# A change to a kernel

A Trainium2 kernel in raw Bass. Each change is traced through the code before it is run; then its result is given, and at the end why.

## The inputs

From the reference program:

~~~python
kernel_name = 'mk_perceiver_d1_seqx_r4_c825d0'
~~~

The reference program's inputs, by name, type and shape:

~~~text
x: float32 [32, 32, 1024]
ctx_4096: float32 [32, 257, 1024]
L0_xattn_Wq: float32 [1024, 1024]
L0_xattn_Wk: float32 [1024, 256]
L0_xattn_Wv: float32 [1024, 256]
L0_xattn_Wo: float32 [1024, 1024]
L0_attn_eta: float32 [1]
L0_ffn_gate_w: float32 [1024, 8]
L0_ffn_expert_w: float32 [8, 1024, 1024]
~~~

## The kernel

This version passes the check below. Parts that the changes do not touch are left out, as marked.

~~~python
from contextlib import ExitStack
import concourse.bass as bass
from concourse import mybir
ALU = mybir.AluOpType
ACT = mybir.ActivationFunctionType
AXX = mybir.AxisListType.X
F32 = mybir.dt.float32
F32R = mybir.dt.float32r
U32 = mybir.dt.uint32
I32 = mybir.dt.int32
P = 128
B = 32
SQ = 32
SK = 257
D = 1024
KC = D // P
NH, NG, DH = 32, 8, 32
REP = NH // NG
KV = NG * DH
NT = B * SQ // P
BT = P // SQ
SCALE = DH ** -0.5
EPS = 1e-5
E = 8
SKP = SK + 1
PASSES = ((0, 0), (0, 1), (1, 0))
SLOT = KC * D
SLOT_BYTES = 4 * SLOT
HIGH0, HIGH1, LOW0, LOW1, STAGE = (i * SLOT_BYTES for i in range(5))
class Shared:
    def __init__(self, nc, ctx):
        sb = lambda *a: ctx.enter_context(nc.sbuf_tensor(*a))
        sem = lambda n: ctx.enter_context(nc.semaphore(n))
        self.ident = sb("ident", [P, P], F32)
        base = nc.sbuf_base
        sb("shared_map", [P, 4 * SLOT + 4 * D], F32)
        self.at = lambda name, offset, shape, dtype=F32: nc.alloc_sbuf_tensor_at(name, shape, dtype, offset=base + offset)
        self.wkv = [self.at("wkv_" + part, HIGH1 + i * SLOT_BYTES // 2, [P, KC, 2 * KV], F32R) for i, part in enumerate("hl")]
        self.cx = self.at("cx", STAGE, [P, 2, 2, D])
        self.oT = self.at("oT", HIGH0, [P, KC, B * SQ])
        self.wo = [self.at("wo_h", HIGH1, [P, KC, D], F32R), self.at("wo_l", LOW1, [P, KC, D], F32R)]
        self.w = [self.at("w_h", HIGH0, [P, 2 * SLOT], F32R), self.at("w_l", LOW0, [P, 2 * SLOT], F32R)]
        self.y_pos = sb("y_pos", [P, 2 * NT], I32)
        self.wts = sb("wts", [P, 2 * NT], F32)
        self.tiles = sb("tiles", [1, 5, COLS], I32)
        self.banks = [ctx.enter_context(nc.psum_tensor(f"bank{i}", [P, 512], F32)) for i in range(8)]
        self.chunk_loaded = [sem(f"chunk_loaded{c}") for c in range(KC)]
# ... lines 48 to 53 stand in the diff
    for t in range(head):
        step(t, t % 2)
    with eng.Fori(0, pairs) as i:
        step(2 * i + head, head % 2)
        step(2 * i + head + 1, (head + 1) % 2)
    for t in range(head + 2 * pairs, n):
        step(t, t % 2)
def wait_apart(eng, sem, value, passed):
    eng.wait_ge(sem, value)
    if not known(value):
        eng.sem_inc(passed, 1)
def known(t):
    return isinstance(t, int)
class Norm:
    def __init__(self, nc, ctx, name):
        self.stats = ctx.enter_context(nc.sbuf_tensor(name + "_stats", [P, 2, 6], F32))
        self.mean_var = ctx.enter_context(nc.sbuf_tensor(name + "_mean_var", [P, 2], F32))
        self.rstd = ctx.enter_context(nc.sbuf_tensor(name + "_rstd", [P, 1], F32))
        self.var_eps = ctx.enter_context(nc.sbuf_tensor(name + "_var_eps", [P, 1], F32))
        self.minus_half = ctx.enter_context(nc.sbuf_tensor(name + "_minus_half", [P, 1], F32))
        self.eps_added = ctx.enter_context(nc.semaphore(name + "_eps_added"))
        self.passed = ctx.enter_context(nc.semaphore(name + "_passed"))
        self.stats_ready = ctx.enter_context(nc.semaphore(name + "_stats_ready"))
        self.var_ready = ctx.enter_context(nc.semaphore(name + "_var_ready"))
        self.rstd_ready = ctx.enter_context(nc.semaphore(name + "_rstd_ready"))
    def on_vector(self, dve, t, out, src):
        for h in range(2):
            dve.bn_stats(self.stats[:, h, :], src[:, h * 512:(h + 1) * 512]).then_inc(self.stats_ready, 1)
        wait_apart(dve, self.stats_ready, 2 * t + 2, self.passed)
        dve.bn_aggr(self.mean_var[:, :], self.stats[:, :, :].rearrange("p a b -> p (a b)")).then_inc(self.var_ready, 1)
        dve.wait_ge(self.rstd_ready, t + 1)
        return dve.tensor_scalar(out, src, self.mean_var[:, 0:1], self.rstd[:, 0:1], ALU.subtract, ALU.mult)
    def start_gpsimd(self, pool):
        pool.memset(self.minus_half[:, :], -0.5).then_inc(self.eps_added, 1)
        pool.wait_ge(self.eps_added, 1)
    def on_gpsimd(self, pool, t):
        wait_apart(pool, self.var_ready, t + 1, self.passed)
# ... lines 91 to 93 left out
def queries(nc, sh, x, wq, wk, wv, context, q_dram, cl):
    with ExitStack() as ctx:
        sb = lambda *a: ctx.enter_context(nc.sbuf_tensor(*a))
        sem = lambda n: ctx.enter_context(nc.semaphore(n))
        ident, banks, wkv, cx, chunk_loaded, cx_loaded = sh.ident, sh.banks, sh.wkv, sh.cx, sh.chunk_loaded, sh.cx_loaded
        wkv_raw = sh.at("wkv_raw", STAGE, [P, KC, 2 * KV])
        wq_raw = sh.at("wq_raw", HIGH0, [P, KC, D])
        wq_s = [sh.at("wq_h", LOW0, [P, KC, D], F32R), sh.at("wq_l", LOW1, [P, KC, D], F32R)]
# ... lines 102 to 122 left out
        def _(sp):
            def load_x(t, par):
                sp.dma_start(x_in[:, par, :], x[bass.ts(t, P), :]).then_inc(x_loaded[par], 16)
# ... lines 126 to 137 left out
            sp.dma_start(cl[:, :], context[:, 2 * P, :]).then_inc(sh.cl_loaded, 16)
# ... lines 139 to 152 left out
        def _(act):
# ... lines 154 to 180 left out
            def store_q(t, par):
                act.wait_ge(qT_l_ready, t + 1)
                for part in range(2):
                    act.dma_start(q_dram[part, bass.ds(t, 1)].rearrange("a p n -> p (a n)"),
# ... lines 185 to 199 left out
        def _(dve):
# ... lines 201 to 205 left out
            def xT_low(t, par):
                for h in range(2):
                    dve.wait_ge(xT_h_ready, 2 * t + h + 1)
                    dve.tensor_tensor(xT[1][:, par, h * 512:(h + 1) * 512], xT_ps[h][:, :],
                                      xT[0][:, par, h * 512:(h + 1) * 512].bitcast(F32), ALU.subtract).then_inc(xT_l_ready, 1)
            def qT_low(t, par):
# ... lines 212 to 214 left out
                for h in range(2):
                    for m in range(4):
                        o = dve.scalar_tensor_tensor(out=by_batch(qT[1][:, par, :])[:, 4 * h + m],
                                                     in0=qT_ps[h][:, m * P:(m + 1) * P].rearrange("p (b q) -> p b q", q=SQ),
                                                     scalar=SCALE, in1=by_batch(qT[0][:, par, :])[:, 4 * h + m].bitcast(F32),
                                                     op0=ALU.mult, op1=ALU.subtract)
# ... lines 221 to 224 left out
            for c in range(KC):
                dve.wait_ge(wq_h_ready, c + 1)
                dve.tensor_tensor(wq_s[1][:, c, :], wq_raw[:, c, :], wq_s[0][:, c, :].bitcast(F32), ALU.subtract).then_inc(wq_ready, 1)
            def step(t, par):
# ... lines 229 to 232 left out
                if known(t) and t == 0:
                    dve.wait_ge(wkv_h_ready, KC)
                    for c in range(KC):
                        dve.tensor_tensor(wkv[1][:, c, :], wkv_raw[:, c, :], wkv[0][:, c, :].bitcast(F32),
                                          ALU.subtract).then_inc(wkv_l_ready, 1)
# ... lines 238 to 283 left out
def context_rows(context, b):
    return context[bass.ds(b, 1), 0:2 * P, :].rearrange("o (p a) n -> p (o a n)", a=2)
# ... lines 286 to 305 left out
def cross_attention(nc, sh, context, wo, q_dram, k_dram, vlast_dram, cl):
    with ExitStack() as ctx:
        sb = lambda *a: ctx.enter_context(nc.sbuf_tensor(*a))
        sem = lambda n: ctx.enter_context(nc.semaphore(n))
        ident, banks, wkv, cx, oT, wo_s, chunk_loaded, cx_loaded = (
            sh.ident, sh.banks, sh.wkv, sh.cx, sh.oT, sh.wo, sh.chunk_loaded, sh.cx_loaded)
        half = SLOT_BYTES // 2
        cT = [sh.at("cT_" + part, LOW0 + i * half, [P, 2, KC, 2 * P], F32R) for i, part in enumerate("hl")]
        kT = [sh.at("kT_" + part, LOW1 + i * half, [P, 2, 2, SKP], F32R) for i, part in enumerate("hl")]
        clT = [sh.at("clT_" + part, LOW1 + i * half + 16 * SKP, [P, KC, P], F32R) for i, part in enumerate("hl")]
        zeros = sh.at("zeros", LOW1 + 16 * SKP + 4 * KC * P, [P, 512])
        vl_sb = sh.at("vl_sb", LOW1 + half + 16 * SKP + 4 * KC * P, [B, KV])
        assert 16 * SKP + 4 * KC * P + 4 * 512 <= half
        wo_raw = [sh.at("wo_raw0", STAGE, [P, KC // 2, D]), sh.at("wo_raw1", LOW0, [P, KC // 2, D])]
# ... lines 320 to 349 left out
        passed = sem("passed1")
# ... lines 351 to 361 left out
        def _(sp):
# ... lines 363 to 368 left out
            def step(b, par):
# ... lines 370 to 381 left out
                for part, ready in enumerate((kT_h_ready, kT_l_ready)):
                    if part == 0:
                        wait_apart(sp, klast_ready, 2 * b + 2, passed)
# ... lines 385 to 399 left out
        def _(pool):
# ... lines 401 to 406 left out
            def q_of_batch(b, part):
                return q_dram[part, bass.ds(b // BT, 1), :, bass.ds((b % BT) * NG * SQ, NG * SQ)].rearrange("o (g d) n -> d (o g) n", g=4)
            def step(b, par):
                st = Stages(b)
                if st.project:
# ... lines 412 to 414 left out
                    for part in range(2):
                        pool.tensor_copy(kT[part][:, par, :, SK - 1:SK], kl[part][:, :, bass.ds(b, 1)].bitcast(F32)).then_inc(klast_ready, 1)
                if st.heads:
                    if not known(b) or b >= 3:
                        pool.wait_ge(o_done, b - 2)
                    pool.dma_start(vl[:, 1 - par, :], vlast_dram[bass.ds(b - 1, 1)].rearrange("o s n -> s (o n)")).then_inc(vl_loaded[1 - par], 16)
# ... lines 421 to 429 left out
        def _(act):
# ... lines 431 to 452 left out
            def step(b, par):
                st = Stages(b)
                for s in range(NG):
                    if st.heads:
                        act.wait_ge(max_done, NG * (b - 1) + s + 1)
                        act.activation(prob[:, 1 - par, s, 0:SK], s_ps[s % 2][:, 0:SK], ACT.Exp, bias=nmax[:, 1 - par, s:s + 1],
# ... lines 459 to 470 left out
                    if s == 5 and st.rest:
                        act.wait_ge(o_turned, b - 1)
                        act.activation(oT[:, :, bass.ds((b - 2) * SQ, SQ)],
# ... lines 474 to 482 left out
        def _(dve):
            def context_low(b, par, m):
                dve.wait_ge(cT_h_ready, 4 * b + m + 1)
                high = cT[0][:, par, 2 * m:2 * m + 2, :].rearrange("p a n -> p (a n)").bitcast(F32)
                dve.tensor_tensor(cT[1][:, par, 2 * m:2 * m + 2, :].rearrange("p a n -> p (a n)"), cT_ps[m % 2][:, :],
                                  high, ALU.subtract).then_inc(cT_l_ready, 1)
            dve.wait_ge(clT_h_ready, 1)
            dve.tensor_tensor(clT[1][:, :, 0:B], cT_ps[0][:, 0:KC * B].rearrange("p (k b) -> p k b", b=B),
                              clT[0][:, :, 0:B].bitcast(F32), ALU.subtract).then_inc(clT_l_ready, 1)
            dve.wait_ge(kl_h_ready, 1)
            dve.tensor_tensor(kl[1][:, :, :].rearrange("p j b -> p (j b)"), k_ps[:, 0:2 * B],
                              kl[0][:, :, :].rearrange("p j b -> p (j b)").bitcast(F32), ALU.subtract).then_inc(kl_l_ready, 1)
            for m in range(4):
                context_low(0, 0, m)
            def step(b, par):
                st = Stages(b)
                for s in range(NG):
# ... lines 500 to 505 left out
                    if s == 3 and st.project:
# ... lines 507 to 509 left out
                        dve.tensor_tensor(kT[1][:, par, :, 0:2 * P], k_ps[:, :].rearrange("p (j n) -> p j n", j=2),
                                          kT[0][:, par, :, 0:2 * P].bitcast(F32), ALU.subtract).then_inc(kT_l_ready, 1)
# ... lines 512 to 522 left out
                    for c in wo_chunks(b, s):
# ... lines 524 to 527 left out
                        dve.tensor_tensor(wo_s[1][:, c, :], wo_loaded(c), wo_s[0][:, c, :].bitcast(F32), ALU.subtract).then_inc(wo_l_ready, 1)
            over_batches(dve, step)
        @block.tensor
        def _(pe):
# ... lines 532 to 584 left out
            pe.wait_ge(sh.cl_loaded, 16)
# ... lines 586 to 655 left out
ROWS = (E - 1) * B * SQ + (COLS - E + 1) * P
def mixing(nc, sh, x, eta, gate, expert_w, x3_dram, n_dram, slot_dram):
    with ExitStack() as ctx:
        sb = lambda *a: ctx.enter_context(nc.sbuf_tensor(*a))
        sem = lambda n: ctx.enter_context(nc.semaphore(n))
        ident, banks, oT, wo_s, chunk_loaded = sh.ident, sh.banks, sh.oT, sh.wo, sh.chunk_loaded
        w_h_ready, w_l_ready, y_pos, wts, tiles = sh.w_h_ready, sh.w_l_ready, sh.y_pos, sh.wts, sh.tiles
        raw = sh.at("expert0_raw", HIGH1, [P, KC, D])
        expert0 = [sh.w[part][:, 0:SLOT].rearrange("p (c n) -> p c n", n=D) for part in range(2)]
        ot = [sb("ot_h", [P, 2, KC, P], F32R), sb("ot_l", [P, 2, KC, P], F32R)]
        x_in, x2 = sh.at("x_in2", STAGE, [P, 2, D]), sh.at("x2", STAGE + 8 * D, [P, 2, D])
# ... lines 667 to 678 left out
        scale = sb("scale", [P, 2, 1], F32)
# ... lines 680 to 683 left out
        gap = sb("gap", [P, 1], F32)
        egap = sb("egap", [P, 1], F32)
# ... lines 686 to 688 left out
        before = sb("before", [P, E], F32)
        ranked = sb("ranked", [P, E], F32)
        row = sb("row", [P, 2, E], F32)
        slot = sb("slot", [P, 2 * NT], I32)
# ... lines 693 to 696 left out
        token = sb("token", [P, NT], I32)
        zero_slots = sb("zero_slots", [P, ROWS // P], I32)
# ... lines 699 to 703 left out
        first = sb("first", [P, E], F32)
        zero8 = sb("zero8", [P, E], F32)
        cut = sb("cut", [P, E], F32)
        slot_f = sb("slot_f", [P, 2 * NT], F32)
        behind = sb("behind", [P, 2 * NT, E], F32)
        cuts = sb("cuts", [P, 2 * NT, E], F32)
        cut_of = sb("cut_of", [P, 2 * NT], F32)
        tile_iota = sb("tile_iota", [1, COLS], F32)
        reached = sb("reached", [1, COLS, E], F32)
        start = sb("start", [1, COLS, E], F32)
        e_f = sb("e_f", [1, 2, COLS], F32)
        f_f = sb("f_f", [1, 2, COLS], F32)
        norm2 = Norm(nc, ctx, "norm2")
        norm3 = Norm(nc, ctx, "norm3")
        o_ps, t_ps, r_ps, g_ps, e_ps = banks[0:2], banks[2:4], banks[4:6], banks[6], banks[7]
        x_loaded = [sem("x2_loaded0"), sem("x2_loaded1")]
        small_loaded, slots_zeroed = sem("small_loaded"), sem("slots_zeroed")
        consts = sem("consts")
        ot_h_ready, ot_l_ready, xo_done, x2_ready, y_ready = sem("ot_h_ready"), sem("ot_l_ready"), sem("xo_done"), sem("x2_ready"), sem("y_ready")
        t_done, t_copied, g_done, blocks, low_ready, prob_ready, probT_ready = (
            sem("t_done"), sem("t_copied"), sem("g_done"), sem("blocks"), sem("low_ready"), sem("prob_ready"), sem("probT_ready"))
        psr_ready, scale_ready, r_done, z_ready, x3_ready, n_ready = (
            sem("psr_ready"), sem("scale_ready"), sem("r_done"), sem("z_ready"), sem("x3_ready"), sem("n_ready"))
        x3_stored = [sem("x3_stored0"), sem("x3_stored1")]
        gate_done, logits_ready, route, gap_ready, egap_ready, both_ready, rank_done, rows_ready = (
            sem("gate_done"), sem("logits_ready"), sem("route"), sem("gap_ready"), sem("egap_ready"), sem("both_ready"),
            sem("rank_done"), sem("rows_ready"))
        scattered, counted, plan, passed = sem("scattered"), sem("counted"), sem("plan"), sem("passed2")
        N_STEPS = NT + 3
        def steps(eng, step):
            pipelined(eng, N_STEPS, step, head=3, tail=4)
        def on(t, lag):
# ... lines 736 to 742 stand in the diff
            return 2 * t - 3
        @block.sync
        def _(sp):
            def load_x(t, par):
                sp.dma_start(x_in[:, par, :], x[bass.ts(t, P), :]).then_inc(x_loaded[par], 16)
            load_x(0, 0)
            load_x(1, 1)
            sp.dma_start(gate_sb[:, :, :], gate.rearrange("(c p) e -> p c e", p=P)).then_inc(small_loaded, 16)
            sp.dma_start(eta_sb[:, :], eta.rearrange("(a b) -> a b", a=1).to_broadcast([P, 1])).then_inc(small_loaded, 16)
            sp.wait_ge(consts, 10)
            sp.dma_start(slot_dram.rearrange("(p n) o -> p (n o)", p=P), zero_slots[:, :]).then_inc(slots_zeroed, 16)
            def step(t, par):
                if (not known(t) or t >= 1) and (not known(t) or t + 1 < NT) and not (known(t) and t < 1):
                    sp.wait_ge(x2_ready, 2 * t)
                    load_x(t + 1, 1 - par)
                if known(t) and t == NT:
                    sp.wait_ge(xo_done, 2 * NT)
                    for c in range(KC):
                        sp.dma_start(raw[:, c, :], expert_w[0, c * P:(c + 1) * P, :]).then_inc(chunk_loaded[c], 16)
                if on(t, 2):
                    sp.wait_ge(n_ready, t - 1)
                    sp.dma_start(n_dram[bass.ds((t - 2) * P, P), :], n[:, par, :]).then_inc(x3_stored[par], 16)
                    sp.dma_start(x3_dram[bass.ds((t - 2) * P, P), :], x3[:, par, :]).then_inc(x3_stored[par], 16)
            steps(sp, step)
            for par in range(2):
                sp.wait_ge(x3_stored[par], 32 * NT // 2)
        @block.gpsimd
        def _(pool):
            pool.memset(probT[:, :], 0.0).then_inc(consts, 1)
            pool.memset(ones[:, :], 1.0).then_inc(consts, 1)
            pool.memset(before[:, :], 0.0).then_inc(consts, 1)
            pool.memset(zero_slots[:, :], 0).then_inc(consts, 1)
            pool.memset(zero8[:, :], 0.0).then_inc(consts, 1)
            pool.iota(expert_iota[:, :], [[1, E]], base=0, channel_multiplier=0, allow_small_or_imprecise_dtypes=True).then_inc(consts, 1)
            pool.iota(region[:, :], [[B * SQ, E]], base=0, channel_multiplier=0, allow_small_or_imprecise_dtypes=True).then_inc(consts, 1)
            pool.iota(token[:, :], [[P, NT]], base=0, channel_multiplier=1).then_inc(consts, 1)
            pool.iota(steps128[:, :, :], [[0, E], [P, NT]], base=0, channel_multiplier=0, allow_small_or_imprecise_dtypes=True).then_inc(consts, 1)
            pool.iota(tile_iota[:, :], [[1, COLS]], base=0, channel_multiplier=0, allow_small_or_imprecise_dtypes=True).then_inc(consts, 1)
            pool.wait_ge(consts, 10)
            pool.affine_select(out=earlier[:, :], in_=ones[:, :], compare_op=ALU.is_gt, fill=0.0, base=0,
                               pattern=[[1, P]], channel_multiplier=-1).then_inc(consts, 1)
            norm2.start_gpsimd(pool)
            norm3.start_gpsimd(pool)
            pool.wait_ge(slots_zeroed, 16)
            def step(t, par):
                if on(t, 1):
                    norm2.on_gpsimd(pool, t - 1)
                if on(t, 2):
                    for h in range(2):
                        pool.wait_ge(z_ready, 2 * (t - 2) + h + 1)
                        if h == 0 and (not known(t) or t >= 4):
                            pool.wait_ge(x3_stored[par], (t - 2 - par) * 16)
                        pool.tensor_tensor(x3[:, par, h * 512:(h + 1) * 512], x2[:, par, h * 512:(h + 1) * 512],
                                           x3z[:, par, h * 512:(h + 1) * 512], ALU.add).then_inc(x3_ready, 1)
                    norm3.on_gpsimd(pool, t - 2)
                if on(t, 3):
                    wait_apart(pool, rows_ready, t - 2, passed)
                    for c in range(2):
                        pool.indirect_dma_start(slot_dram, bass.IndirectOffsetOnAxis(ap=slot_of(t - 3, c), axis=0),
                                                token_of(t - 3), None).then_inc(scattered, 16)
            def slot_of(t, c):
                return slot[:, bass.ds(2 * t + c, 1)]
            def token_of(t):
                return token[:, bass.ds(t, 1)]
# ... lines 807 to 812 stand in the diff
                if not known(t) or t >= 2:
                    act.wait_ge(xo_done, 2 * t - 2)
                act.activation(ot[0][:, par, :, :], oT[:, :, bass.ds(t * P, P)], ACT.Copy).then_inc(ot_h_ready, 1)
            ot_high(0, 0)
            def copy_turned(dst, number):
                for h in range(2):
                    act.wait_ge(t_done, 2 * number + h + 1)
                    act.activation(dst[:, h * 512:(h + 1) * 512], t_ps[h][:, :], ACT.Copy).then_inc(t_copied, 1)
            def step(t, par):
                if on(t, -1) and on(t, 0):
                    ot_high(t + 1, 1 - par)
                if on(t, 1):
                    if not known(t) or t >= 2:
                        act.wait_ge(g_done, t - 1)
                    copy_turned(yT, turned_before(t))
                if on(t, 2):
# ... lines 829 to 841 stand in the diff
            steps(act, step)
        @block.vector
        def _(dve):
            def ot_low(t, par):
                dve.wait_ge(ot_h_ready, t + 1)
                dve.tensor_tensor(ot[1][:, par, :, :], oT[:, :, bass.ds(t * P, P)], ot[0][:, par, :, :].bitcast(F32), ALU.subtract).then_inc(ot_l_ready, 1)
            ot_low(0, 0)
            dve.wait_ge(consts, 11)
            dve.wait_ge(small_loaded, 32)
            def step(t, par):
                if on(t, 1):
                    dve.wait_ge(x_loaded[1 - par], (t - 2 + par) * 8 + 16)
                    if not known(t) or t >= 3:
                        dve.wait_ge(x3_ready, 2 * (t - 3) + 2)
                    for h in range(2):
                        dve.wait_ge(xo_done, 2 * (t - 1) + h + 1)
# ... lines 858 to 876 stand in the diff
                        q = slice(b * SQ, (b + 1) * SQ)
                        dve.tensor_copy(scores[q, :], g_ps[q, q]).then_inc(blocks, 1)
                    dve.wait_ge(blocks, 4 * t)
                    dve.tensor_reduce(low[:, :], scores[:, :], AXX, ALU.min).then_inc(low_ready, 1)
                    dve.wait_ge(prob_ready, t)
                    dve.reciprocal(scale[:, 1 - par, :], psum_row[:, :]).then_inc(psr_ready, 1)
                    if not known(t) or t >= 2:
                        dve.wait_ge(r_done, 2 * (t - 1))
                    for b in range(BT):
                        q = slice(b * SQ, (b + 1) * SQ)
                        o = dve.transpose(probT[q, q], prob[q, :])
# ... lines 888 to 898 stand in the diff
            def route_tile(t):
                c = 12 * t
                dve.wait_ge(gate_done, t + 1)
                chain(dve.tensor_copy(logits[:, :], e_ps[:, 0:E]), c + 1)
                chain(dve.max(top[:, :], logits[:, :]), c + 2)
                dve.tensor_tensor(gap[:, :], top[:, 1:2], top[:, 0:1], ALU.subtract).then_inc(gap_ready, 1)
                chain(dve.max_index(top_i[:, :], top[:, :], logits[:, :]), c + 3)
                chain(dve.tensor_copy(chosen_f[:, :], top_i[:, 0:2]), c + 4)
                for k in range(2):
                    chain(dve.tensor_scalar(hot[:, k, :], expert_iota[:, :], chosen_f[:, k:k + 1], None, ALU.is_equal), c + 5 + k)
                dve.tensor_tensor(both[:, :], hot[:, 0, :], hot[:, 1, :], ALU.add).then_inc(both_ready, 1)
            def rank_tile(t):
                c = 12 * t
                dve.wait_ge(egap_ready, t + 1)
                chain(dve.tensor_scalar(chosen_f[:, 0:1], egap[:, :], 1.0, None, ALU.add), c + 7)
                chain(dve.reciprocal(wts[:, bass.ds(2 * t, 1)], chosen_f[:, 0:1]), c + 8)
                dve.tensor_tensor(wts[:, bass.ds(2 * t + 1, 1)], egap[:, :], wts[:, bass.ds(2 * t, 1)], ALU.mult)
                dve.wait_ge(rank_done, t + 1)
                chain(dve.tensor_tensor(ranked[:, :], e_ps[:, 64:64 + E], region[:, :], ALU.add), c + 9)
                dve.tensor_tensor(before[:, :], before[:, :], both[:, :], ALU.add)
                chain(dve.tensor_tensor(row[:, :, :], hot[:, :, :], ranked[:, :].unsqueeze(1).to_broadcast([P, 2, E]), ALU.mult), c + 10)
                chain(dve.tensor_reduce(slot_f[:, bass.ds(2 * t, 2)], row[:, :, :], AXX, ALU.add), c + 11)
                chain(dve.tensor_copy(slot[:, bass.ds(2 * t, 2)], slot_f[:, bass.ds(2 * t, 2)]), c + 12)
                dve.sem_inc(rows_ready, 1)
            steps(dve, step)
            pc = [0]
            def then(o):
                pc[0] += 1
                o.then_inc(plan, 1)
                dve.wait_ge(plan, pc[0])
            dve.wait_ge(counted, 1)
            then(dve.tensor_copy(counts[:, :], e_ps[:, 0:E]))
            then(dve.tensor_tensor(over[:, :, :], counts[:, :].unsqueeze(2).to_broadcast([P, E, NT]), steps128[:, :, :], ALU.is_gt))
# ... lines 932 to 937 left out
            then(dve.tensor_tensor(first[:, :], first[:, :], n_tiles1[:, :], ALU.subtract))
# ... lines 939 to 944 left out
            then(dve.tensor_tensor(f_f[:, 1, :], tile_iota[:, :], e_f[:, 1, :], ALU.subtract))
# ... lines 946 to 949 left out
            then(dve.tensor_tensor(f_f[:, 0, :], e_f[:, 0, :], e_f[:, 1, :], ALU.mult))
            then(dve.tensor_copy(tiles[:, 2, :], f_f[:, 0, :]))
            then(dve.scalar_tensor_tensor(out=cut[:, :], in0=first[:, :], scalar=-float(P), in1=region[:, :], op0=ALU.mult, op1=ALU.add))
            then(dve.tensor_tensor(behind[:, :, :], slot_f[:, :].unsqueeze(2).to_broadcast([P, 2 * NT, E]),
                                   region[:, :].unsqueeze(1).to_broadcast([P, 2 * NT, E]), ALU.is_ge))
            then(dve.tensor_tensor(cuts[:, :, :], behind[:, :, :], cut[:, :].unsqueeze(1).to_broadcast([P, 2 * NT, E]), ALU.mult))
            then(dve.tensor_reduce(cut_of[:, :], cuts[:, :, :], AXX, ALU.max))
            then(dve.tensor_tensor(behind[:, :, 0], slot_f[:, :], cut_of[:, :], ALU.subtract))
            then(dve.tensor_copy(y_pos[:, :], behind[:, :, 0]))
        @block.tensor
        def _(pe):
            def product(t, par, unit):
                h = unit // 4
                if unit == 0:
                    pe.wait_ge(ot_l_ready, t + 1)
                if unit % 4 == 0 and (not known(t) or t >= 1):
                    pe.wait_ge(x2_ready, 2 * (t - 1) + h + 1)
                for k in range(unit % 4 * 2, unit % 4 * 2 + 2):
                    for m, (a, b) in enumerate(PASSES):
                        o = pe.matmul(o_ps[h][:, :], ot[a][:, par, k, :], wo_s[b][:, k, h * 512:(h + 1) * 512],
                                      start=(k == 0 and m == 0), stop=(k == KC - 1 and m == 2))
                if unit % 4 == 3:
                    o.then_inc(xo_done, 1)
            def turn(src, number):
                for k in range(KC):
                    if k % 4 == 0 and (not known(number) or number >= 1):
                        pe.wait_ge(t_copied, 2 * (number - 1) + k // 4 + 1)
                    o = pe.transpose(t_ps[k // 4][:, k % 4 * P:(k % 4 + 1) * P], src[:, k * P:(k + 1) * P], ident[:, :])
                    if k % 4 == 3:
                        o.then_inc(t_done, 1)
            def step(t, par):
                if known(t) and t == 1:
# ... lines 982 to 988 stand in the diff
                    if unit == 2 and on(t, 2):
                        pe.wait_ge(probT_ready, t - 1)
                        for h in range(2):
                            if not known(t) or t >= 3:
                                pe.wait_ge(z_ready, 2 * (t - 3) + h + 1)
                            pe.matmul(r_ps[h][:, :], probT[:, :], y[:, par, h * 512:(h + 1) * 512], start=True, stop=True).then_inc(r_done, 1)
                    if unit == 4 and on(t, 1):
                        pe.wait_ge(y_ready, t)
                        turn(y[:, 1 - par, :], turned_before(t))
                    if unit == 6 and on(t, 2):
                        pe.wait_ge(n_ready, t - 1)
                        turn(n[:, par, :], turned_before(t) + (1 if on(t, 1) else 0))
                    if unit == 6 and on(t, 1):
                        pe.wait_ge(t_copied, 2 * turned_before(t) + 2)
                        if not known(t) or t >= 2:
                            pe.wait_ge(blocks, 4 * (t - 1))
                        for k in range(KC):
                            o = pe.matmul(g_ps[:, 0:P], yT[:, k * P:(k + 1) * P], yT[:, k * P:(k + 1) * P], start=(k == 0), stop=(k == KC - 1))
                        o.then_inc(g_done, 1)
                    if on(t, 0):
                        product(t, par, unit)
                if on(t, 2):
                    pe.wait_ge(t_copied, 2 * (turned_before(t) + (1 if on(t, 1) else 0)) + 2)
                    if not known(t) or t >= 3:
                        pe.wait_ge(rows_ready, t - 2)
                    for k in range(KC):
                        o = pe.matmul(e_ps[:, 0:E], nT[:, k * P:(k + 1) * P], gate_sb[:, k, :], start=(k == 0), stop=(k == KC - 1))
                    o.then_inc(gate_done, 1)
            steps(pe, step)
            pe.wait_ge(rows_ready, NT)
            pe.matmul(e_ps[:, 0:E], ones[:, :], before[:, :], start=True, stop=True).then_inc(counted, 1)
def experts(nc, sh, expert_w, n_dram, slot_dram, x3_dram, y_dram, raw):
    with ExitStack() as ctx:
        sb = lambda *a: ctx.enter_context(nc.sbuf_tensor(*a))
# ... lines 1023 to 1033 stand in the diff
        def entry(eng, i, what, most):
            return eng.value_load(tiles[0:1, what, bass.ds(i, 1)], min_val=0, max_val=most)
        def steps(eng, step, unused=None):
            def step_if_used(i, par):
                if known(i) and i < E:
                    step(i, par)
                    return
                used = entry(eng, i, 3, 1)
                with eng.If(used > 0):
                    step(i, par)
                if unused:
                    with eng.If(used < 1):
                        unused(i, par)
            pipelined(eng, MT, step_if_used, head=3, tail=2)
        block = ctx.enter_context(nc.Block())
        @block.sync
# ... lines 1050 to 1055 stand in the diff
                for c in range(KC):
                    sp.wait_ge(w_l_ready, KC * e - KC + c + 1)
                    load_chunk(e, c)
            for c in range(KC):
                sp.wait_ge(w_l_ready, KC * (E - 1) + c + 1)
                sp.dma_start(raw[:, c, :], x3_dram[c * P:(c + 1) * P, :]).then_inc(sh.x3_loaded, 16)
        @block.gpsimd
        def _(pool):
            def first_row(i):
                e = entry(pool, i, 0, E - 1)
                j = entry(pool, i, 1, COLS - E)
                return pool.snap(e * (B * SQ) + j * P, min_val=0, max_val=ROWS - P)
            def load_idx(i, par):
                pool.dma_start(idx[:, par:par + 1], slot_dram[bass.ds(first_row(i), P), :]).then_inc(idx_loaded, 16)
# ... lines 1070 to 1091 stand in the diff
            pool.wait_ge(idx_loaded, used * 16 + 48)
            pool.wait_ge(y_stored, 16 * MT)
        @block.scalar
        def _(act):
            def rows_high(i, par):
                if not known(i) or i >= 2:
                    act.wait_ge(y_done, 2 * i - 2)
                for h in range(2):
                    act.wait_ge(gT_done, 2 * i + h + 1)
                    act.activation(gT[0][:, par, h * 512:(h + 1) * 512], t_ps[h][:, :], ACT.Copy).then_inc(gT_h_ready, 1)
            def split_high(e, slot):
                for c in range(KC):
                    act.wait_ge(chunk_loaded[c], 16 * e + 48)
                    act.activation(w[0][:, bass.ds(slot + c * D, D)], raw[:, c, :], ACT.Copy).then_inc(w_h_ready, 1)
            rows_high(0, 0)
            def step(i, par):
                rows_high(i + 1, 1 - par)
                flag = entry(act, i, 2, 1)
                e = entry(act, i, 0, E - 1)
                with act.If(flag > 0):
                    if not known(i) or i >= 1:
                        act.wait_ge(y_done, 2 * i)
                    split_high(e + 1, (e + 1) % 2 * SLOT)
                if not known(i) or i >= 2:
                    act.wait_ge(y_stored, 16 * i - 16)
                act.wait_ge(y_done, 2 * i + 1)
                act.activation(y_sb[:, par, 0:512], y_ps[par][0][:, :], ACT.Copy).then_inc(y0_copied, 1)
            steps(act, step)
        @block.vector
        def _(dve):
            def rows_low(i, par):
                for h in range(2):
                    dve.wait_ge(gT_h_ready, 2 * i + h + 1)
                    dve.tensor_tensor(gT[1][:, par, h * 512:(h + 1) * 512], t_ps[h][:, :],
                                      gT[0][:, par, h * 512:(h + 1) * 512].bitcast(F32), ALU.subtract).then_inc(gT_l_ready, 1)
            def split_low(e, slot):
                for c in range(KC):
                    dve.wait_ge(w_h_ready, KC * e + c + 1)
                    dve.tensor_tensor(w[1][:, bass.ds(slot + c * D, D)], raw[:, c, :],
                                      w[0][:, bass.ds(slot + c * D, D)].bitcast(F32), ALU.subtract).then_inc(w_l_ready, 1)
            rows_low(0, 0)
            def step(i, par):
# ... lines 1134 to 1138 left out
                if not known(i) or i >= 2:
                    dve.wait_ge(y_stored, 16 * i - 16)
                dve.wait_ge(y_done, 2 * i + 2)
                dve.tensor_copy(y_sb[:, par, 512:D], y_ps[par][1][:, :]).then_inc(y1_copied, 1)
            steps(dve, step)
        @block.tensor
        def _(pe):
            def turn(i, par):
                pe.wait_ge(xg_loaded, 16 * i + 16)
                for k in range(KC):
                    if k % 4 == 0 and (not known(i) or i >= 1):
                        pe.wait_ge(gT_l_ready, 2 * i - 1 + k // 4)
                    o = pe.transpose(t_ps[k // 4][:, k % 4 * P:(k % 4 + 1) * P], xg[:, par, k * P:(k + 1) * P], ident[:, :])
# ... lines 1152 to 1154 left out
            def step(i, par):
                e = entry(pe, i, 0, E - 1)
                slot = pe.snap(e % 2 * SLOT, min_val=0, max_val=SLOT)
                pe.wait_ge(w_l_ready, KC * e + KC)
# ... lines 1159 to 1162 left out
                for unit in range(KC):
                    h = unit // 4
                    if unit == 4:
                        turn(i + 1, 1 - par)
                    for k in range(unit % 4 * 2, unit % 4 * 2 + 2):
                        for n, (a, b) in enumerate(PASSES):
                            o = pe.matmul(y_ps[par][h][:, :], gT[a][:, par, k * P:(k + 1) * P],
                                          w[b][:, bass.ds(slot + (k * D + h * 512), 512)],
                                          start=(k == 0 and n == 0), stop=(k == KC - 1 and n == 2))
                    if unit % 4 == 3:
                        o.then_inc(y_done, 1)
            steps(pe, step)
def combine(nc, sh, y_dram, out, raw):
    assert KC == NT
    with ExitStack() as ctx:
        sem = lambda n: ctx.enter_context(nc.semaphore(n))
        x3, y_pos, wts = raw, sh.y_pos, sh.wts
        yy = sh.at("yy", HIGH0, [P, 2 * NT, D])
# ... lines 1181 to 1184 left out
        def _(pool):
            for t in range(NT):
                for k in range(2):
                    pool.indirect_dma_start(yy[:, 2 * t + k, :], None, y_dram, bass.IndirectOffsetOnAxis(
                        ap=y_pos[:, 2 * t + k:2 * t + k + 1], axis=0)).then_inc(y_loaded[t], 16)
        @block.vector
        def _(dve):
            dve.wait_ge(sh.x3_loaded, 16 * NT)
# ... lines 1193 to 1205 left out
def program(nc, x, context, wq, wk, wv, wo, eta, gate, expert_w, out):
    scratch = lambda name, shape, dt: nc.dram_tensor(name, shape, dt, kind="Internal").ap()
# ... lines 1208 to 1211 left out
    n_dram = scratch("n_scratch", [B * SQ, D], F32)
    slot_dram = scratch("slot_scratch", [ROWS, 1], I32)
    y_dram = scratch("y_scratch", [MT * P, D], F32)
    with ExitStack() as ctx:
        sh = Shared(nc, ctx)
        with nc.sbuf_tensor("cl", [B, D], F32) as cl:
            queries(nc, sh, x, wq, wk, wv, context, q_dram, cl)
            cross_attention(nc, sh, context, wo, q_dram, k_dram, vlast_dram, cl)
        mixing(nc, sh, x, eta, gate, expert_w, x3_dram, n_dram, slot_dram)
        with nc.sbuf_tensor("raw", [P, KC, D], F32) as raw:
            experts(nc, sh, expert_w, n_dram, slot_dram, x3_dram, y_dram, raw)
            combine(nc, sh, y_dram, out, raw)
# ... lines 1224 to 1246 left out
~~~

## The check

Each version is built for the chip and then run in the instruction-level simulator with its race detector on. The run must end, and the outputs must be finite and agree with the reference within bounds. A version can fail by a data race, a semaphore race, a deadlock, NaN or inf, wrong values, a read of memory that it has not written, or a refusal by the build. The simulator fills memory that was never written with NaN and refuses most reads of bytes that still belong to an earlier tile.

## Change 1, to the kernel above

~~~diff
--- before.py
+++ after.py
@@ -48,6 +48,9 @@
         self.cl_loaded, self.cx_loaded = sem("cl_loaded"), [sem("cx_loaded0"), sem("cx_loaded1")]
         self.w_h_ready, self.w_l_ready = sem("w_h_ready"), sem("w_l_ready")
         self.x3_loaded = sem("x3_loaded")
+        self.idx = sb("idx", [P, 2], I32)
+        self.xg = self.at("xg", STAGE, [P, 2, D])
+        self.idx_loaded, self.xg_loaded = sem("idx_loaded"), sem("xg_loaded")
 def pipelined(eng, n, step, head=1, tail=1):
     assert head % 2 == 1
     pairs = (n - head - tail) // 2
@@ -736,7 +739,7 @@
             return not known(t) or 0 <= t - lag < NT
         block = ctx.enter_context(nc.Block())
         def expert0_chunks(t):
-            return range(KC // 2 * (t - NT - 1), KC // 2 * (t - NT)) if known(t) and t > NT else ()
+            return {NT + 1: range(0, 5), NT + 2: range(5, KC)}.get(t, ()) if known(t) else ()
         def turned_before(t):
             if known(t):
                 return sum((0 <= s - 1 < NT) + (0 <= s - 2 < NT) for s in range(t))
@@ -807,6 +810,12 @@
             for t in range(N_STEPS):
                 step(t, t % 2)
             pool.wait_ge(scattered, 16 * 2 * NT)
+            pool.dma_start(sh.idx[:, 0:1], slot_dram[0:P, :]).then_inc(sh.idx_loaded, 16)
+            pool.wait_ge(x2_ready, 2 * NT)
+            for par in range(2):
+                pool.wait_ge(x3_stored[par], 32 * NT // 2)
+            pool.wait_ge(sh.idx_loaded, 16)
+            pool.indirect_dma_start(sh.xg[:, 0, :], None, n_dram, bass.IndirectOffsetOnAxis(ap=sh.idx[:, 0:1], axis=0)).then_inc(sh.xg_loaded, 16)
         @block.scalar
         def _(act):
             def ot_high(t, par):
@@ -829,13 +838,13 @@
                     if not known(t) or t >= 3:
                         act.wait_ge(gate_done, t - 2)
                     copy_turned(nT, turned_before(t) + (1 if on(t, 1) else 0))
+                if on(t, 3):
+                    act.wait_ge(gap_ready, t - 2)
+                    act.activation(egap[:, :], gap[:, :], ACT.Exp).then_inc(egap_ready, 1)
                 if on(t, 1):
                     act.wait_ge(low_ready, t)
                     act.activation(prob[:, :], scores[:, :], ACT.Exp, bias=low[:, 0:1], scale=-1.0,
                                    accum_out=psum_row[:, :]).then_inc(prob_ready, 1)
-                if on(t, 3):
-                    act.wait_ge(gap_ready, t - 2)
-                    act.activation(egap[:, :], gap[:, :], ACT.Exp).then_inc(egap_ready, 1)
                 for c in expert0_chunks(t):
                     act.wait_ge(chunk_loaded[c], 48)
                     act.activation(expert0[0][:, c, :], raw[:, c, :], ACT.Copy).then_inc(w_h_ready, 1)
@@ -858,19 +867,26 @@
                         dve.tensor_tensor(x2[:, 1 - par, h * 512:(h + 1) * 512], o_ps[h][:, :], x_in[:, 1 - par, h * 512:(h + 1) * 512], ALU.add).then_inc(x2_ready, 1)
                     dve.wait_ge(x2_ready, 2 * t)
                     norm2.on_vector(dve, t - 1, y[:, 1 - par, :], x2[:, 1 - par, :]).then_inc(y_ready, 1)
-                if on(t, 3):
-                    route_tile(t - 3)
                 if on(t, 2):
                     if not known(t) or t >= 4:
                         dve.wait_ge(x3_stored[par], (t - 2 - par) * 16)
+                    wait_apart(dve, scale_ready, t - 1, passed)
                     for h in range(2):
                         dve.wait_ge(r_done, 2 * (t - 2) + h + 1)
                         dve.scalar_tensor_tensor(out=x3z[:, par, h * 512:(h + 1) * 512], in0=r_ps[h][:, :], scalar=scale[:, par, :],
                                                  in1=y[:, par, h * 512:(h + 1) * 512], op0=ALU.mult, op1=ALU.add).then_inc(z_ready, 1)
+                if on(t, 3):
+                    route_tile(t - 3)
+                if on(t, 2):
                     dve.wait_ge(x3_ready, 2 * (t - 2) + 2)
                     norm3.on_vector(dve, t - 2, n[:, par, :], x3[:, par, :]).then_inc(n_ready, 1)
                 if on(t, -1) and on(t, 0):
                     ot_low(t + 1, 1 - par)
+                for c in expert0_chunks(t):
+                    dve.wait_ge(w_h_ready, c + 1)
+                    dve.tensor_tensor(expert0[1][:, c, :], raw[:, c, :], expert0[0][:, c, :].bitcast(F32), ALU.subtract).then_inc(w_l_ready, 1)
+                if on(t, 3):
+                    rank_tile(t - 3)
                 if on(t, 1):
                     dve.wait_ge(g_done, t)
                     for b in range(BT):
@@ -888,11 +904,6 @@
                     o.then_inc(probT_ready, 1)
                     dve.wait_ge(psr_ready, t)
                     dve.tensor_scalar(scale[:, 1 - par, :], scale[:, 1 - par, :], eta_sb[:, 0:1], None, ALU.mult).then_inc(scale_ready, 1)
-                if on(t, 3):
-                    rank_tile(t - 3)
-                for c in expert0_chunks(t):
-                    dve.wait_ge(w_h_ready, c + 1)
-                    dve.tensor_tensor(expert0[1][:, c, :], raw[:, c, :], expert0[0][:, c, :].bitcast(F32), ALU.subtract).then_inc(w_l_ready, 1)
             def chain(o, count):
                 o.then_inc(route, 1)
                 wait_apart(dve, route, count, passed)
@@ -982,7 +993,7 @@
                     pe.wait_ge(consts, 11)
                     pe.wait_ge(small_loaded, 32)
                 for unit in range(KC):
-                    if unit == 5 and on(t, 3):
+                    if unit == 7 and on(t, 3):
                         pe.wait_ge(both_ready, t - 2)
                         pe.matmul(e_ps[:, 64:64 + E], earlier[:, :], both[:, :], start=True, stop=False)
                         pe.matmul(e_ps[:, 64:64 + E], ones[:, :], before[:, :], start=False, stop=True).then_inc(rank_done, 1)
@@ -1023,11 +1034,11 @@
         sem = lambda n: ctx.enter_context(nc.semaphore(n))
         ident, banks, w, tiles, chunk_loaded, w_h_ready, w_l_ready = (
             sh.ident, sh.banks, sh.w, sh.tiles, sh.chunk_loaded, sh.w_h_ready, sh.w_l_ready)
-        idx = sb("idx", [P, 2], I32)
         gT = [sb("gT_h", [P, 2, D], F32R), sb("gT_l", [P, 2, D], F32R)]
-        xg, y_sb = sh.at("xg", STAGE, [P, 2, D]), sh.at("y_sb", STAGE + 8 * D, [P, 2, D])
+        idx, xg, idx_loaded, xg_loaded = sh.idx, sh.xg, sh.idx_loaded, sh.xg_loaded
+        y_sb = sh.at("y_sb", STAGE + 8 * D, [P, 2, D])
         t_ps, y_ps = banks[0:2], [banks[2:4], banks[4:6]]
-        idx_loaded, xg_loaded, y_stored = sem("idx_loaded"), sem("xg_loaded"), sem("y_stored")
+        y_stored = sem("y_stored")
         gT_done, gT_h_ready, gT_l_ready = sem("gT_done"), sem("gT_h_ready"), sem("gT_l_ready")
         y_done, y0_copied, y1_copied = sem("y_done"), sem("y0_copied"), sem("y1_copied")
         passed = sem("passed3")
@@ -1050,6 +1061,7 @@
         def _(sp):
             def load_chunk(e, c):
                 sp.dma_start(raw[:, c, :], expert_w[bass.ds(e, 1), c * P:(c + 1) * P, :].rearrange("o p n -> p (o n)")).then_inc(chunk_loaded[c], 16)
+            sp.wait_ge(xg_loaded, 32)
             for c in range(KC):
                 load_chunk(1, c)
             with sp.Fori(2, E) as e:
@@ -1070,22 +1082,23 @@
             def gather(i, par):
                 wait_apart(pool, idx_loaded, 16 * i + 16, passed)
                 pool.indirect_dma_start(xg[:, par, :], None, n_dram, bass.IndirectOffsetOnAxis(ap=idx[:, par:par + 1], axis=0)).then_inc(xg_loaded, 16)
-            for i in range(2):
-                load_idx(i, i)
-                gather(i, i)
-                pool.wait_ge(xg_loaded, 16 * i + 16)
+            load_idx(1, 1)
+            pool.wait_ge(xg_loaded, 16)
+            gather(1, 1)
             load_idx(2, 0)
             def step(i, par):
+                if known(i) and i == 0:
+                    pool.wait_ge(xg_loaded, 32)
                 pool.wait_ge(gT_done, 2 * i + 2)
                 gather(i + 2, par)
                 pool.wait_ge(xg_loaded, 16 * i + 48)
                 load_idx(i + 3, 1 - par)
                 pool.wait_ge(y0_copied, i + 1)
                 pool.wait_ge(y1_copied, i + 1)
+                if not known(i) or i >= 1:
+                    pool.wait_ge(y_stored, 16 * i)
                 store(i, par)
             def store(i, par):
-                if not known(i) or i >= 1:
-                    pool.wait_ge(y_stored, 16 * i)
                 pool.dma_start(y_dram[bass.ds(i * P, P), :], y_sb[:, par, :]).then_inc(y_stored, 16)
             steps(pool, step, unused=store)
             used = pool.value_load(tiles[0:1, 4, 0:1], min_val=E, max_val=MT)
~~~

### Trace

1. The hunks, in the diff's order.
 - `Shared`: `idx`, `xg` at STAGE, and semaphores `idx_loaded`, `xg_loaded` become shared.
 - `expert0_chunks`: split 5/3 in place of 4/4.
 - Mixing pool tail: load of `sh.idx[:, 0:1]`, gather into `sh.xg[:, 0, :]`.
 - Mixing act: `egap` Exp goes before `prob` Exp.
 - Mixing dve: new order x3z, `route_tile`, norm3, `ot_low`, expert lows, `rank_tile`, then the `g_done` part; new wait on `scale_ready`.
 - PE: the rank matmuls move from unit 5 to unit 7 (bank 7, columns 64 to 71).
 - Experts: names taken from `sh`; sp waits `xg_loaded` 32; pool prologue rewritten; the `y_stored` wait leaves `store`.

2. Memory of `xg`. NT = 8 and D = 1024. `xg` covers STAGE to STAGE+8192 bytes per partition, which is exactly `x_in2`; `x2` starts at STAGE+8*D. Does the early gather overwrite an x tile still needed? It writes half 0, last used by tile 6. The pool does `pool.wait_ge(x2_ready, 2 * NT)`, 16, and the adds that read `x_in` carry those increments. Their own wait on `x_loaded` orders the loads too. The `x2_ready` wait closes this.

3. Sources of that gather. `n_dram`: each parity has 4 tiles with 2 stores of 16, 128 in all, and `32 * NT // 2` is 128. The count is full for both parities, so all rows have landed. `slot_dram[0:P]`: zeroed behind `slots_zeroed` 16, scattered behind `scattered` 256 (16 DMAs), and read afterwards. The offsets are waited for with `idx_loaded` 16. DMAs on one queue give no order, by the Trainium skill's DMA page, "Two DMAs through the same engine are not ordered", but each dependence here has a full completion count.

4. Is row 0 the right base for tile 0? `first_row(0)` is e*1024 + j*128. The first E tiles always run and `used` is at least E; `step` for tile 0 works with expert 0 loaded first. The plan arithmetic is partly left out; with each expert given at least one tile, as `n_tiles1` and `min_val=E` suggest, tile 0 is e=0, j=0, giving row 0.

5. The gather issued just before the block end. It touches `sh.idx`, `sh.xg` and `n_dram`, none released with mixing's stack. `raw` in experts may reuse mixing's freed bytes, but the gather does not touch those. `sp.wait_ge(xg_loaded, 32)` only delays the chunk loads.

6. Experts' counts. `load_idx(1,1)` takes `idx_loaded` from 16 to 32; 16 was already waited for. `pool.wait_ge(xg_loaded, 16)` precedes `gather(1,1)`, so two gathers never fill one count together. `load_idx(2,0)` overwrites idx column 0 only after gather 0 finished reading it. Step 0 waits `xg_loaded` 32, then `gT_done` 2, then gathers tile 2 (`idx_loaded` 48), waits 48, and loads column 1, whose reader gather 1 ended at 32. A middle trip, i=4: gather 6 waits idx 112, then xg 112, as before. The final wait `used * 16 + 48` equals 3 loads plus one per used tile. The sp wait for 32 can be met only by gathers 0 and 1, since gather 2 is issued after the pool saw 32. Gather 1 needs nothing from sp, so there is no cycle.

7. `unused=store` now has no `y_stored` wait. Can several stores in flight confuse a wait? Used tiles form a prefix. With u used tiles, the last used pool step waits `y_stored` 16*(u-1) after both copies, and the copies come after act's and dve's waits for 16*(u-1)-16. In an unused trip neither act nor dve waits on it. The only later wait is `pool.wait_ge(y_stored, 16 * MT)`, the sum of all stores, which no partial mix can meet. The stores only read `y_sb`, written since u is at least 8, and go to distinct rows. That final wait closes the suspicion. Used trips keep the same wait just before their store.

8. `scale_ready`. At step t the wait is t-1; increments came in steps 1 to t-1. First trip t=2: 1. Middle t=5: 4. Last t=9: 8, the total. All come earlier in dve's own order, so it is satisfiable. The read of `scale[:, par, :]` is thereby ordered after its write, which same-engine order alone would not ensure (VectorE page, the DRAIN warning). `y[:, par]` is ordered through `r_done`, as PE waited on `y_ready`.

9. Does the new order form a cycle? Take t=5. PE units 0 to 3 need `x2_ready`, done first by dve. Unit 2 needs `probT_ready` 4 (step 4). dve then has `r_done`, does x3z; `route_tile(2)` needs `gate_done` 3, issued at the end of PE step 4. Then x3 from the pool, `n_ready`. PE unit 6 turns n, with act copying yT then nT, act needing `gate_done` 3. PE computes `g_done`; unit 7 has `both_ready` 3 and gives `rank_done`. Act does `egap` after `gap_ready` 3. dve's `rank_tile(2)` has both inputs; only then `g_done`, `low`, and act's `prob`. Had act kept `prob` before `egap`, dve would wait on act and act on dve; the moved Exp line prevents that. PE's gate matmul waits `rows_ready` 3, which `rank_tile(2)` supplies after `rank_done`. No cycle.

10. Last trips. At t=9, dve expert lows 0 to 4 wait on `w_h_ready` 1 to 5; act reaches those after nT and egap, both fed by earlier dve work. `rank_tile(6)` follows. At t=10, chunks 5 to 7, then `rank_tile(7)`. The ranges cover 0 to 7 once, with `w_h_ready` and `w_l_ready` each reaching 8. The raw loads begin after `xo_done` 16, so oT at HIGH0 and wo_h at HIGH1 are dead; steps 9 and 10 are known because tail=4 gives 7 to 10.

11. Bank 7 and small tiles. The rank matmuls wait on `both_ready`, which follows dve's read of the logits; its start clears bank bits but not data (PSUM page, zero region), and the old gate group has ended. dve reads columns 64 to 71 before `rows_ready`, and the next gate matmul waits for that. `egap`: act's next write needs `gap_ready` from `route_tile`, after the prior `rank_tile` read it. `gap`: dve rewrites it after `egap_ready`. `both` and `before` are rewritten after `rank_done`. Chain counts stay 12t+1 to 12t+12 in order.

12. Space and names: `idx` adds 8 bytes before mixing; `base` is unchanged since it is taken earlier. A total cannot be formed. `sb`, `sem` and `self.at` exist in `Shared.__init__`. The int32 offset load and row gather have the same form as the earlier ones, on the pool queue.

13. Weighing: no fault found. The riskiest access is the gather into `sh.xg[:, 0, :]` over `x_in2`, closed by the `x2_ready` 16 wait with the two `x3_stored` waits. Next is the unguarded unused store, closed by the sum wait. The forecast is a pass; residual doubt lies in left-out plan lines and in the detector's view of overlapping stores.

Verdict before the run: it passes the check (chance of passing: 85 in 100).

### Result

The version passed the check.

## Why change 1 passed

A near version failed with a data race:

~~~text
RaceCondition: Single-core race (core 0)
READ(scale) without proper synchronization with prior op WRITE(scale) which is DVE instruction #1060, but this READ is only synchronized with DVE instructions through #1059.
Prior Instruction I-5276 : DVE TensorScalarPtr wait:S[psr_ready]>=8 out=[dt.float32@scale_set+1:[[2, 128], [1, 1]]] in=[dt.float32@scale_set+1:[[2, 128], [1, 1]], dt.float32@eta_sb_set:[[1, 128], [1, 1]]] op0=AluOpType.mult reverse0=False op1=AluOpType.bypass reverse1=False apply_transpose=False is_tensor_scalar_addr=False is_scalar_tensor_tensor=False is_tensor_tensor_scan=False negate_second_output=False  update:S[scale_ready]++1
[cut]
~~~

From that version to this one:

~~~diff
--- before.py
+++ after.py
@@ -871,4 +871,5 @@
                     if not known(t) or t >= 4:
                         dve.wait_ge(x3_stored[par], (t - 2 - par) * 16)
+                    wait_apart(dve, scale_ready, t - 1, passed)
                     for h in range(2):
                         dve.wait_ge(r_done, 2 * (t - 2) + h + 1)
~~~

The weakest place is the read of `scale[:, par, :]` in x3z at the last such step, t=9. In steps 2 to 8, `norm2.on_vector` runs first and waits on `stats_ready` increments issued after the previous step's `scale` write. At t=9 `on(t, 1)` is false, so that cover is gone. The kernel before the change still had `route_tile(6)` in front of x3z, with its `chain` waits, and `rank_tile(5)` after the write. The change moves `route_tile` behind x3z, and moves `rank_tile` and the expert lows ahead of the write.

Without `wait_apart(dve, scale_ready, t - 1, passed)`, the read has only `x3_stored` and `r_done`. PE raises `r_done` after `probT_ready`, which comes from the transpose just before the `scale` write. The message agrees: the write, #1060, has `psr_ready>=8` (step 8), and the read is synchronized only through #1059, likely that transpose. With the line, t=9 waits for `scale_ready` 8, an increment carried by the write itself. The rule is in the message, and the VectorE page says the same: the DRAIN does not make a same-engine read-after-write safe. A simulator pass settles nothing about the chip.

The trace in hindsight. The forecast was right. Step 8 decided it: it recounted the `scale_ready` values (1, 4, 8) and said same-engine order alone would not protect the read. It did not isolate t=9, the one step that has no other cover, and step 13 ranked the `sh.xg` gather as riskiest instead. Step 4 rested on the plan lines left out and on a guess from `n_tiles1` and `min_val=E`; step 12 could form no space total. The pass settles, for the simulator, the doubts over the tile 0 base row and the overlapping unused stores. Step 9 is sound too: with `rank_tile` moved ahead of the `low` reduction, `prob` before `egap` would close a cycle.

To carry over. When blocks on VectorE are reordered in a pipelined loop, check each same-engine read-after-write in the tail steps too, where a neighbouring stage whose semaphore waits gave the cover no longer runs.
